# A change to a kernel

A Trainium2 kernel in raw Bass. Each change is traced through the code before it is run; then its result is given, and at the end why.

## The inputs

From the reference program:

~~~python
kernel_name = 'mk_macaron_d2_jaxref_r8_ec32c8'
~~~

The reference program's inputs, by name, type and shape:

~~~text
L0_attn_x: float32 [16, 256, 128]
L0_attn_Wq: float32 [128, 128]
L0_attn_Wk: float32 [128, 128]
L0_attn_Wv: float32 [128, 128]
L0_attn_Wbeta: float32 [16, 128]
L0_attn_bbeta: float32 [16]
L0_attn_Wmix: float32 [16, 128]
L0_attn_bmix: float32 [16]
L0_attn_Wgate: float32 [8, 128]
L0_attn_bgate: float32 [8]
L0_attn_Wout: float32 [128, 128]
L0_attn_bout: float32 [128]
L0_attn_ln_g: float32 [128]
L0_attn_ln_b: float32 [128]
L0_ffn_CB: float32 [128, 128]
L0_ffn_SCB: float32 [128]
L0_ffn_bias: float32 [128]
L1_attn_Wk: float32 [128, 128]
L1_attn_bk: float32 [128]
L1_attn_gk: float32 [128]
L1_attn_betak: float32 [128]
L1_attn_Wq: float32 [128, 128]
L1_attn_bq: float32 [128]
L1_attn_gq: float32 [128]
L1_attn_betaq: float32 [128]
L1_attn_Wv: float32 [128, 128]
L1_attn_bv: float32 [128]
L1_attn_gv: float32 [128]
L1_attn_betav: float32 [128]
L1_ffn_Wq: float32 [128, 128]
L1_ffn_bq: float32 [128]
L1_ffn_Wk: float32 [128, 128]
L1_ffn_bk: float32 [128]
L1_ffn_Wv: float32 [128, 128]
L1_ffn_bv: float32 [128]
L1_ffn_Wo: float32 [128, 128]
L1_ffn_bo: float32 [128]
L1_ffn_router_w: float32 [128, 1]
L1_ffn_router_b: float32 [1]
L1_ffn_W1: float32 [4, 128, 512]
L1_ffn_b1: float32 [4, 512]
L1_ffn_W2: float32 [4, 512, 128]
L1_ffn_b2: float32 [4, 128]
L1_ffn_ln1_g: float32 [128]
L1_ffn_ln1_b: float32 [128]
L1_ffn_ln2_g: float32 [128]
L1_ffn_ln2_b: float32 [128]
~~~

## The kernel

This version passes the check below. Parts that the changes do not touch are left out, as marked.

~~~python
from contextlib import ExitStack
import numpy as np
import concourse.bass as bass
from concourse import mybir
ALU = mybir.AluOpType
ACT = mybir.ActivationFunctionType
AX_X = mybir.AxisListType.X
F32 = mybir.dt.float32
BF16 = mybir.dt.bfloat16
I32 = mybir.dt.int32
P = 128
SEQS, T = 16, 256
TILES = SEQS * T // P
TP = 4
N = TP * P
PAIRS = TILES // TP
H0, J0, D0 = 8, 2, 16
HJ = H0 * J0
H1, D1 = 16, 8
FF, EXPERTS = 512, 4
CH = FF // P
SLOTS = 6
KROWS = SLOTS * D1 + 2
LN_EPS, DEN_EPS = 1e-5, 1e-6
PHASES = ("ffn", "linear", "ffn", "heads", "experts", "attn", "heads", "experts")
ROWS = ("scb", "qbias", "bmg", "bout", "lng", "lnb", "bv", "bo", "ln1g", "ln1b", "ln2g", "ln2b", "rw", "rb",
        "b2_0", "b2_1", "b2_2", "b2_3", "abk", "abq", "abv", "agk", "agq", "agv", "aek", "aeq", "aev", "decay")
ROW = {name: i for i, name in enumerate(ROWS)}
PACK = {}
# ... lines 30 to 35 left out
PACKED = _at
BETA_ROWS = (0, 64, 96)
def need(engine, sem, value):
    if not isinstance(value, int) or value > 0:
        engine.wait_ge(sem, value)
class Link:
    def __init__(self, engine, sem, index, per):
        self.engine, self.sem, self.start, self.per, self.k = engine, sem, index * per, per, 0
    def __call__(self, instruction):
        instruction.then_inc(self.sem, 1)
        self.k += 1
        need(self.engine, self.sem, self.start + self.k)
    def close(self):
        assert self.k == self.per, (self.k, self.per)
def over(ap, shape):
    return ap.to_broadcast(shape)
def program(nc, x, pack, rows, w1, w2, out):
    with ExitStack() as ctx:
        def sb(name, shape, dt=F32, scope=ctx):
            return scope.enter_context(nc.sbuf_tensor(name, shape, dt))
        def sem(name):
            return ctx.enter_context(nc.semaphore(name))
        bank = [ctx.enter_context(nc.psum_tensor(f"bank{i}", [P, 512], F32)) for i in range(8)]
        def tiles(b):
            return bank[b][:, :].rearrange("p (t c) -> p t c", t=TP)
        X = sb("X", [P, TILES, P])
        W = sb("W", [P, PACKED - HJ * P])
        R = sb("R", [P, len(ROWS), P])
# ... lines 64 to 69 left out
        mv = sb("mv", [P, TP, 2])
        ve = sb("ve", [P, TP])
        rs = sb("rs", [P, TP])
# ... lines 73 to 76 left out
        scr_q = nc.dram_tensor("scr_q", (2, SLOTS, P, T), BF16, kind="Internal").ap()
        scr_k = nc.dram_tensor("scr_k", (2, SLOTS, P, T), BF16, kind="Internal").ap()
        scr_m = nc.dram_tensor("scr_m", (2, 2, H1, T), BF16, kind="Internal").ap()
        LOADS = 3 + 2 * EXPERTS
        def wt(name):
            a, n = PACK[name]
            return W[:, a:a + n]
        def row(name):
            return R[:, ROW[name], :]
        def row4(name):
            return over(R[:, ROW[name]:ROW[name] + 1, :], [P, TP, P])
        with ExitStack() as early:
            FY = [sb(f"FY{i}", [P, TP, P], scope=early) for i in range(2)]
            FYT = [sb(f"FYT{i}", [P, N], scope=early) for i in range(2)]
            XB = [sb(f"XB{i}", [P, TP, P], scope=early) for i in range(2)]
            SEL = sb("SEL", [P, HJ, P], BF16, scope=early)
# ... lines 93 to 96 left out
            YT0 = sb("YT0", [P, N], scope=early)
            ex = sb("ex", [P, 2, N], scope=early)
            re = sb("re", [P, 2, N], scope=early)
            qf = sb("qf", [P, N], scope=early)
            kT = [sb(f"kT{i}", [P, N], scope=early) for i in range(2)]
            QX = [sb(f"QX{i}", [P, 2, H0, T], scope=early) for i in range(2)]
# ... lines 103 to 106 left out
            BT = sb("BT", [P, TP, P], scope=early)
            STK = [sb(f"STK{i}", [P, 2, 384], BF16, scope=early) for i in range(2)]
            MG = sb("MG", [P, TP, 40], scope=early)
            mx = sb("mx", [P, TP, H0], scope=early)
            E0 = sb("E0", [P, TP, 40], scope=early)
            E1 = sb("E1", [P, TP, 40], scope=early)
            SD = sb("SD", [P, TP, 32], scope=early)
            RD = sb("RD", [P, TP, 32], scope=early)
            WM = [sb(f"WM{i}", [P, TP, HJ], scope=early) for i in range(2)]
            VG = [sb(f"VG{i}", [P, TP, H0, 32], scope=early) for i in range(2)]
            DD0 = [sb(f"DD0_{i}", [P, 1024], scope=early) for i in range(2)]
            DD1 = [sb(f"DD1_{i}", [P, 512], scope=early) for i in range(2)]
            SS = [sb(f"SS{i}", [P, 768], scope=early) for i in range(2)]
            A0 = [sb(f"A0_{i}", [P, 4, T], scope=early) for i in range(2)]
            A1 = [sb(f"A1_{i}", [P, 4, P], scope=early) for i in range(2)]
            OT0 = [sb(f"OT0_{i}", [P, 4, T], scope=early) for i in range(2)]
            den = sb("den", [P, HJ], scope=early)
            rec = sb("rec", [P, HJ], scope=early)
            rw0 = sb("rw0", [P, HJ], scope=early)
            PR = sb("PR", [P, HJ, D0], scope=early)
            YO = sb("YO", [P, TP, P], scope=early)
            YOT = sb("YOT", [P, N], scope=early)
            HR = sb("HR", [P, TP, P], scope=early)
            HN = sb("HN", [P, TP, P], scope=early)
            HG = sb("HG", [P, TP, P], scope=early)
        late = ctx
        X1 = sb("X1", [P, TILES, P])
        QS = [sb(f"QS{i}", [P, 2, H1 // 2, T], BF16, scope=late) for i in range(2)]
        KS = [sb(f"KS{i}", [P, 2, H1 // 2, T], BF16, scope=late) for i in range(2)]
        V1 = [sb(f"V1_{i}", [P, TP, H1, 32], scope=late) for i in range(2)]
        VS = sb("VS", [P, TP, P], scope=late)
        PB = [sb(f"PB{i}", [P, 2, T], scope=late) for i in range(4)]
# ... lines 139 to 143 left out
        PQ = [sb(f"PQ_{i}", [P, 3, N], BF16, scope=late) for i in range(2)]
        OT1 = [sb(f"OT1_{i}", [P, 4, T], scope=late) for i in range(2)]
        NM = sb("NM", [P, TP, H1], scope=late)
        MH = [sb(f"MH{i}", [H1, 2, T], BF16, scope=late) for i in range(2)]
        ones = sb("ones", [2, H1 // 2 * T * 2], BF16, scope=late)
        rec1 = sb("rec1", [P, TP, H1], scope=late)
        AN = sb("AN", [P, TP, P], scope=late)
        ANT = sb("ANT", [P, N], scope=late)
        Z = sb("Z", [P, TP, P], scope=late)
        ZN = sb("ZN", [P, TP, P], scope=late)
        ZG = sb("ZG", [P, TP, P], scope=late)
        with ExitStack() as shared:
            XS = [sb(f"XS{i}", [P, TP, P], scope=shared) for i in range(2)]
            XT = [sb(f"XT{i}", [P, N], scope=shared) for i in range(2)]
            HB = [sb(f"HB{i}", [P, CH, N], scope=shared) for i in range(2)]
            YB = sb("YB", [P, TP, P], scope=shared)
            AC = Z
            KP = YB
            key = [sb(f"key{i}", [P, TP], scope=shared) for i in range(3)]
            kint = sb("kint", [P, TP], I32, scope=shared)
            MK = [sb(f"MK{i}", [P, EXPERTS, TP], scope=shared) for i in range(2)]
            EN = ZN
            EG = ZG
        with ExitStack() as shared:
            YV, YVT, kqT, PAT, PA, YX = Y1, YT1, qk32, qkr, OT1[0], (VS, Z)
            KQV = [sb(f"KQV{i}", [P, TP, 3, P], scope=shared) for i in range(2)]
            RAW = sb("RAW", [P, TP, 3, P], scope=shared)
# ... lines 171 to 209 left out
            e0 = sem("lin_e0")
# ... lines 211 to 217 left out
            s = sem("lin_s")
            scopied = sem("lin_scopied")
# ... lines 220 to 335 left out
        def token_stats(dve, src, st_, mv_, ve_, link, var_sem):
            for t in range(TP):
                last = dve.bn_stats(st_[:, t, :], src(t))
            link(last)
            dve.memset(tick[:, :], 0.0)
            for t in range(TP):
                last = dve.bn_aggr(mv_[:, t, :], st_[:, t, :])
            link(last)
            dve.tensor_scalar(ve_[:, :], mv_[:, :, 1], LN_EPS, None, ALU.add).then_inc(var_sem, 1)
        def token_norm(dve, src, dst, mv_, rs_):
            for t in range(TP):
                last = dve.tensor_scalar(dst(t), src(t), mv_[:, t, 0:1], rs_[:, t:t + 1], ALU.subtract, ALU.mult)
            return last
        def pairs(engine, step):
            with engine.Fori(0, PAIRS // 2) as it:
                step(it)
        def linear_steps(engine, step):
            step(-1, 1, True, False, False)
            step(0, 0, True, True, False)
            with engine.Fori(0, PAIRS // 2 - 1) as it:
                step(it * 2 + 1, 1, True, True, True)
                step(it * 2 + 2, 0, True, True, True)
            step(PAIRS - 1, 1, False, True, True)
            step(PAIRS, 0, False, False, True)
        def heads_steps(engine, step):
            step(-1, 1, True, False, False, False)
            step(0, 0, True, True, False, False)
            step(1, 1, True, True, True, True)
            with engine.Fori(0, PAIRS // 2 - 2) as it:
                step(it * 2 + 2, 0, True, True, True, True, True, True)
                step(it * 2 + 3, 1, True, True, True, True, True, True)
            step(PAIRS - 2, 0, True, True, True, True, True, True)
            step(PAIRS - 1, 1, False, True, True, True, True, True)
            step(PAIRS, 0, False, False, True, True, True, True)
            step(PAIRS + 1, 1, False, False, False, False, True, True)
        def attn_steps(engine, step):
            step(-2, 0, True, False, False)
            step(-1, 1, True, True, False)
            with engine.Fori(0, PAIRS // 2 - 1) as it:
                step(it * 2, 0, True, True, True)
                step(it * 2 + 1, 1, True, True, True)
            step(PAIRS - 2, 0, False, True, True)
            step(PAIRS - 1, 1, False, False, True)
        def run_phases(engine, phases):
            for name, run, xp in schedule:
                phases[name](run, xp)
# ... lines 382 to 396 left out
                def move_max(n, b, par):
                    written, loaded = (A.mwr0, A.mwr1)[b], (A.ml0, A.ml1)[b]
                    need(sp, (A.m0ev, A.m1ev)[b], n + (g8 + 1))
                    sp.dma_start(scr_m[b].rearrange("s h t -> h s t"), MH[b][:, :, :]).then_inc(written, 16)
                    need(sp, written, n * 16 + (16 * g8 + 16))
                    for a in range(2):
                        r = 64 * a + SLOTS * D1
                        sp.dma_start(QS[par][r:r + 2, b, :, :],
                                     scr_m[b].rearrange("s (g a) t -> a s g t", a=2)[a]).then_inc(loaded, 16)
                def load_parts(n, b, par):
                    for a in range(2):
                        for scr, dst in ((scr_q, QS), (scr_k, KS)):
                            sp.dma_start(dst[par][64 * a:64 * a + SLOTS * D1, b, :, :].rearrange("p g t -> p (g t)"),
                                         scr[b, :, 64 * a:64 * a + 64, :].rearrange("s (d g) t -> s d (g t)", d=D1)
                                         ).then_inc((A.qkl0, A.qkl1)[b], 16)
# ... lines 412 to 457 left out
        def _(pool):
            def power(var_sem, rstd_sem, count, ve_, rs_):
                need(pool, var_sem, count)
                pool.tensor_tensor(rs_[:, :], ve_[:, :], half[:, 0:ve_.shape[1]], ALU.pow).then_inc(rstd_sem, 1)
            def ffn(run, xp):
                def step(it):
                    n0 = it * 2
                    for b in range(2):
                        power(F.var, F.rstd, n0 + (8 * run + 1 + b), (ve, ve2)[b], (rs, rs2)[b])
                    for b in range(2):
                        need(pool, x_done, n0 + (8 * xp - 1 + b))
                        pool.tensor_tensor(XB[b][:, :, :], X[:, bass.ds((n0 + b) * TP, TP), :], row4("qbias"),
                                           ALU.add).then_inc(F.xb, 1)
                pairs(pool, step)
            def linear(run, xp):
                def step(n, par, pre, main, post):
                    if pre:
                        power(L.var, L.rstd, n + 2, ve, rs)
                    for i in range(8):
                        if post and i == 6:
                            power(L.var2, L.rstd2, n, ve2, rs2)
                        if post and i == 7:
                            need(pool, L.hn, n)
                            pool.tensor_tensor(HG[:, :, :], HN[:, :, :], row4("lng"), ALU.mult).then_inc(L.hg, 1)
                            need(pool, L.hg, n)
                            pool.tensor_tensor(HG[:, :, :], HG[:, :, :], row4("lnb"), ALU.add).then_inc(L.xd, 1)
                        if main:
                            j = n * 8 + i
                            need(pool, L.bcused, j * 3 + 3)
                            need(pool, L.scopied, j * 2 + 2)
                            need(pool, L.av, j - 1)
                            s = SS[i % 2][:, 512:768].rearrange("p (h o t) -> p h o t", h=2, o=1)
                            pool.tensor_tensor(A1[i % 2][:, :, :].rearrange("p (h j) t -> p h j t", h=2),
                                               DD1[i % 2][:, :].rearrange("p (h j t) -> p h j t", h=2, j=2),
                                               over(s, [P, 2, 2, P]), ALU.mult).then_inc(L.a1, 1)
                    if main:
                        need(pool, L.norm, n + 1)
                        need(pool, L.hr, n)
                        pool.tensor_tensor(YR0[:, :, :], Y0[par][:, :, :], row4("bout"), ALU.add).then_inc(L.yr, 1)
                linear_steps(pool, step)
            def heads(run, xp):
                g8 = 8 * run
                def step(n, par, pre, mx, att, prev, post=False, tail=False):
# ... lines 501 to 522 left out
                    if post:
                        need(pool, A.zn, c - 1)
                        pool.tensor_tensor(ZG[:, :, :], ZN[:, :, :], row4("ln1g"), ALU.mult).then_inc(A.zg, 1)
                        need(pool, A.zg, c - 1)
                        pool.tensor_tensor(X1[:, bass.ds((n - 2) * TP, TP), :], ZG[:, :, :], row4("ln1b"),
                                           ALU.add).then_inc(A.x1, 1)
                    if mx:
                        need(pool, A.norm, c + 1)
                        need(pool, A.z, c - 1)
                        pool.tensor_tensor(YR1[par][:, :, :], Y1[par][:, :, :], row4("bo"), ALU.add).then_inc(A.yr, 1)
                if run == 0:
                    need(pool, x_done, 8 * xp)
# ... lines 535 to 542 left out
            def experts(run, xp):
                def step(n, par, pre, main, post):
                    if post:
                        c = n + 8 * run
                        power(E.var, E.rstd, c, ve, rs)
                        need(pool, E.norm, c)
                        pool.tensor_tensor(EG[:, :, :], EN[:, :, :], row4("ln2g"), ALU.mult).then_inc(E.g, 1)
                        need(pool, E.g, c)
                        pool.tensor_tensor(EG[:, :, :], EG[:, :, :], row4("ln2b"), ALU.add).then_inc(E.b, 1)
                linear_steps(pool, step)
            def attn(run, xp):
                def rows3(name):
                    k = ROW[name]
                    return over(R[:, k:k + 3, :].rearrange("p (o k) c -> p o (k c)", o=1), [P, TP, 3 * P])
                def step(n, par, pre, mid, main):
# ... lines 558 to 560 left out
                    if mid:
                        need(pool, V.norm12, n + 2)
                        w = KQV[other][:, :, :, :].rearrange("p t k c -> p t (k c)")
                        pool.tensor_tensor(w, w, rows3("agk"), ALU.mult).then_inc(V.g, 1)
                        need(pool, V.g, n + 2)
                        pool.tensor_tensor(w, w, rows3("aek"), ALU.add).then_inc(V.kqv, 1)
# ... lines 567 to 585 left out
        def _(act):
            def ffn(run, xp):
                def step(it):
                    n0 = it * 2
                    for b in range(2):
                        need(act, F.turned, n0 + (8 * run + 1 + b))
                        act.activation(FYT[b][:, :], bank[b][:, :], ACT.Copy).then_inc(F.copied, 1)
                pairs(act, step)
            def linear(run, xp):
                hmask = wt("hmask")
                def step(n, par, pre, main, post):
                    other = 1 - par
                    for i in range(8):
                        if (main, pre)[i == 7]:
                            need(act, L.a0, n * 8 + i)
                            need(act, L.a1, n * 8 + i)
                            ss = SS[(i + 1) % 2]
                            need(act, L.s, n * 16 + (2 * i + 3))
                            act.activation(ss[:, 0:512], bank[2][:, :], ACT.Copy).then_inc(L.scopied, 1)
                            need(act, L.s, n * 16 + (2 * i + 4))
                            act.activation(ss[:, 512:768], bank[3][:, 0:T], ACT.Copy).then_inc(L.scopied, 1)
                        if (i == 0 and post) or (i == 4 and main):
                            done = n * 2 + i // 4 - 1
                            need(act, L.av, done * 4 + 4)
                            if i == 4:
                                need(act, L.pt, done * 2 - 2)
                            for h in range(2):
                                act.activation(OT0[1 - i // 4][:, 2 * h:2 * h + 2, :],
                                               bank[4 + h][:, :].rearrange("p (r t) -> p r t", r=2),
                                               ACT.Copy).then_inc(L.ocopied, 1)
                        if pre and i == 2:
                            need(act, L.turned, n + 2)
                            need(act, L.vmg, n + 1)
                            act.activation(YT0[:, :], bank[6][:, :], ACT.Copy).then_inc(L.copied, 1)
                        if pre and i == 3:
                            need(act, L.qf, n + 1)
                            for h, b in ((0, 7), (1, 6)):
                                need(act, L.qk, n * 2 + (3 + h))
                                act.activation(ex[:, h, :], bank[b][:, :], ACT.Exp).then_inc(L.exp4, 1)
                                act.activation(re[:, h, :], bank[b][:, :], ACT.Relu).then_inc(L.exp4, 1)
                        if i == 4:
                            if post:
                                need(act, L.yoT, n)
                                act.activation(YOT[:, :], bank[6][:, :], ACT.Copy).then_inc(L.yoc, 1)
                        if pre and i in (5, 6):
                            need(act, L.qf, n + 2)
                            for h in range(4 * (i - 5), 4 * (i - 5) + 4):
                                act.activation(QX[other][:, :, h, :], qf[:, :].rearrange("p (b t) -> p b t", b=2),
                                               ACT.Copy, scale=hmask[:, h:h + 1]).then_inc(L.qx, 1)
                        if pre and i == 4:
                            need(act, L.e0, n + 2)
                            act.activation(E1[:, :, :], E0[:, :, :], ACT.Exp).then_inc(L.e1, 1)
                        if pre and i == 6:
                            need(act, L.bT, n + 2)
                            bt = bank[7][:, :].rearrange("p (b t) -> p b t", b=2)
                            act.activation(STK[other][:, :, 1:T], bt[:, :, 1:T], ACT.Copy).then_inc(L.stk, 1)
                            act.activation(STK[other][:, :, T + 1:T + P], bt[:, :, P + 1:T],
                                           ACT.Copy).then_inc(L.stk, 1)
                linear_steps(act, step)
            def heads(run, xp):
                g8 = 8 * run
                def step(n, par, pre, mx, att, prev, post=False, tail=False):
                    c = n + g8
                    for i in range(32):
                        b, s = i // 16, i % 16
                        if att:
# ... lines 652 to 654 left out
                            act.activation(PB[i % 4][:, :, :], bank[i % 2][:, :].rearrange("p (k t) -> p k t", k=2),
                                           ACT.Exp).then_inc(A.e, 1)
                        if (i == 1 and tail) or (i == 17 and att):
                            blk = c * 2 + (-3 if i == 1 else -2)
# ... lines 659 to 682 left out
            def experts(run, xp):
                def load(n, par):
                    c = n + 8 * run
                    need(act, A.x1, c + 1)
                    need(act, E.acc, c * 4 - 7)
                    act.activation(XS[par][:, :, :], X1[:, bass.ds(n * TP, TP), :], ACT.Copy).then_inc(E.xs, 1)
                def step(n, par, pre, main, post):
                    c = n + 8 * run
# ... lines 691 to 730 left out
        def _(pe):
# ... lines 732 to 748 left out
            def linear(run, xp):
# ... lines 750 to 764 left out
                def decays(n, i, par, c):
                    b, s = i // 4, i % 4
                    need(pe, L.bcused, n * 24 + (3 * i + c - 1))
                    for k in range(2 if c < 2 else 4):
                        hj = 4 * s + 2 * c + k if c < 2 else 4 * s + k
                        o, w = (k * T, T) if c < 2 else (k * P, P)
                        last = pe.matmul(bank[(3 * i + c) % 2][:, o:o + w], SEL[:, hj, :],
                                         STK[par][:, b, 0:T] if c < 2 else STK[par][:, b, T:T + P],
                                         start=True, stop=True)
                    last.then_inc(L.bc, 1)
                def scores(n, i, par, u):
                    b, s = i // 4, i % 4
                    need(pe, L.scopied, n * 16 + (2 * i + u - 1))
                    q = QX[par][:, b, 2 * s:2 * s + 2, :]
                    k = b * T + u * P
                    pe.matmul(bank[2 + u][:, 0:(T if u else 2 * T)], kT[par][:, k:k + P], q[:, :, P:T] if u else q,
                              start=True, stop=True).then_inc(L.s, 1)
                def turn_sums(n, main, b):
                    for t in (2 * b, 2 * b + 1):
# ... lines 784 to 791 left out
                        for r in range(4):
                            last = pe.transpose(bank[6 + t % 2][:, r * P:(r + 1) * P],
                                                OT0[b][:, r, (t % 2) * P:(t % 2) * P + P], ident)
                        last.then_inc(L.pt, 1)
                def step(n, par, pre, main, post):
                    other = 1 - par
                    for i in range(8):
# ... lines 799 to 826 left out
                            last.then_inc(L.turned, 1)
                        if pre and i == 3:
                            need(pe, L.copied, n + 2)
                            need(pe, L.ptused, n * 4)
                            pe.matmul(bank[7][:, :], wt("q0"), YT0[:, :], start=True, stop=True).then_inc(L.qk, 1)
                            pe.matmul(bank[6][:, :], wt("k0"), YT0[:, :], start=True, stop=True).then_inc(L.qk, 1)
                        if i == 4:
                            if pre:
                                need(pe, L.exp4, n * 4 + 6)
                                for t in range(TP):
                                    last = pe.matmul(bank[7][:, 40 * t:40 * t + 40], YT0[:, t * P:(t + 1) * P],
                                                     W[:, vm0 + P:vm0 + 168], start=True, stop=True)
                                last.then_inc(L.mg, 1)
                            if post:
                                if pre:
                                    need(pe, L.exp4, n * 4 + 8)
                                need(pe, L.yo, n * 4)
                                for t in range(TP):
                                    last = pe.transpose(bank[6][:, t * P:(t + 1) * P], YO[:, t, :], ident)
                                last.then_inc(L.yoT, 1)
                        if post and i == 5:
                            if pre:
                                need(pe, L.e0, n + 2)
# ... lines 850 to 867 left out
            def heads(run, xp):
                g8 = 8 * run
                def rows_of(s):
                    return s % 2, s // 2
                def weigh(q, par, seq, b, s):
                    need(pe, A.e, q + 1)
                    if s % 8 == 0:
                        need(pe, A.ocopied, seq * 2 + (s // 8 - 1))
                    o = bank[4 + s // 8][32 * (s % 4):32 * (s % 4) + 32, (s // 4 % 2) * T:(s // 4 % 2) * T + T]
                    for kt in range(2):
                        last = pe.matmul(o, V1[par][:, 2 * b + kt, s, :], PB[s % 4][:, kt, :],
                                         start=(kt == 0), stop=(kt == 1))
                    last.then_inc(A.pv, 1)
                def step(n, par, pre, mx, att, prev, post=False, tail=False):
                    c = n + g8
                    other = 1 - par
                    for i in range(32):
# ... lines 885 to 922 left out
                        if post and 2 <= i < 6:
# ... lines 924 to 930 left out
                            for r in range(4):
                                last = pe.transpose(bank[6 + t % 2][:, r * P:(r + 1) * P],
                                                    OT1[t // 2][:, r, (t % 2) * P:(t % 2) * P + P], ident)
                            last.then_inc(A.pt, 1)
                        if pre and i == 7:
                            need(pe, A.norm, c + 2)
# ... lines 937 to 1058 left out
        def _(dve):
            def xs(n):
                return lambda t: X[:, bass.ds(n * TP + t, 1), :].rearrange("p o c -> p (o c)")
            def ffn(run, xp):
                def step(it):
# ... lines 1064 to 1068 left out
                    for b in range(2):
                        need(dve, F.rstd, n0 + (8 * run + 1 + b))
                        token_norm(dve, xs(n0 + b), lambda t, b=b: FY[b][:, t, :], (mv, mv2)[b],
                                   (rs, rs2)[b]).then_inc(F.norm, 1)
                    for b in range(2):
                        need(dve, F.mm, n0 + (8 * run + 1 + b))
                        need(dve, F.xb, n0 + (8 * run + 1 + b))
                        dve.tensor_tensor(X[:, bass.ds((n0 + b) * TP, TP), :], tiles(2 + b), XB[b][:, :, :],
                                          ALU.add).then_inc(x_done, 1)
                    link.close()
                pairs(dve, step)
            def linear(run, xp):
                def finish_tile(link, n, t, other):
                    ps = bank[6 + t % 2][:, :].rearrange("p (h e) -> p h e", e=32)
                    need(dve, L.pt, n * 4 + (t - 3))
                    link(dve.tensor_scalar(den[:, :], ps[:, :, D0], DEN_EPS, None, ALU.add))
                    link(dve.reciprocal(rec[:, :], den[:, :]))
                    link(dve.tensor_tensor(rw0[:, :], rec[:, :], WM[other][:, t, :], ALU.mult))
                    dve.tensor_tensor(PR[:, :, :], ps[:, :, 0:D0], over(rw0[:, :].unsqueeze(2), [P, HJ, D0]),
                                      ALU.mult).then_inc(L.ptused, 1)
                    need(dve, L.ptused, n * 4 + (t - 3))
                    pr = PR[:, :, :].rearrange("p (h j) e -> p h j e", j=J0)
                    dve.tensor_tensor(YO[:, t, :].rearrange("p (h e) -> p h e", e=D0), pr[:, :, 0, :],
                                      pr[:, :, 1, :], ALU.add).then_inc(L.yo, 1)
                def slot(n, i):
                    j = n * 8 + i
                    need(dve, L.a0, j - 1)
                    for c in range(3):
                        if c == 2:
                            need(dve, L.bcused, j * 3 + 2)
                            need(dve, L.scopied, j * 2 + 1)
                            need(dve, L.av, j - 1)
                            s = SS[i % 2][:, 0:512].rearrange("p (h o t) -> p h o t", h=2, o=1)
                            dve.tensor_tensor(A0[i % 2][:, :, :].rearrange("p (h j) t -> p h j t", h=2),
                                              DD0[i % 2][:, :].rearrange("p (h j t) -> p h j t", h=2, j=2),
                                              over(s, [P, 2, 2, T]), ALU.mult).then_inc(L.a0, 1)
                            need(dve, L.a1, j - 1)
                        need(dve, L.bc, j * 3 + (c + 1))
                        dst = DD0[i % 2][:, 512 * c:512 * c + 512] if c < 2 else DD1[i % 2][:, :]
                        dve.tensor_tensor_scan(dst, bank[(3 * i + c) % 2][:, :], (I0 if c < 2 else I1)[:, :], 0.0,
                                               ALU.mult, ALU.add).then_inc(L.bcused, 1)
                def step(n, par, pre, main, post):
                    other = 1 - par
                    if pre:
                        link_ln, link_beta = Link(dve, L.link_ln, n + 1, 2), Link(dve, L.link_beta, n + 1, 7)
                        link_gate = Link(dve, L.link_gate, n + 1, 4)
                    if post:
                        link_post, link_out = Link(dve, L.link_post, n - 1, 12), Link(dve, L.link_out, n - 1, 2)
                    for i in range(8):
                        if pre and i == 0:
                            need(dve, x_done, n + (8 * xp - 6))
                            token_stats(dve, xs(n + 1), st, mv, ve, link_ln, L.var)
                        if main:
                            slot(n, i)
                        if pre and i == 1:
                            need(dve, L.rstd, n + 2)
                            need(dve, L.yr, n)
                            token_norm(dve, xs(n + 1), lambda t: Y0[other][:, t, :], mv, rs).then_inc(L.norm, 1)
                        if post and i in (0, 1):
                            for t in (2 * i, 2 * i + 1):
                                finish_tile(link_post, n, t, other)
                        if pre and i == 4:
                            need(dve, L.qx, n * 8 + 8)
                            need(dve, L.exp4, n * 4 + 6)
                            dve.scalar_tensor_tensor(out=qf[:, :], in0=ex[:, 0, :], scalar=1.0, in1=re[:, 0, :],
                                                     op0=ALU.min, op1=ALU.add)
                            need(dve, L.exp4, n * 4 + 8)
                            dve.scalar_tensor_tensor(out=kT[other][:, :], in0=ex[:, 1, :], scalar=1.0,
                                                     in1=re[:, 1, :], op0=ALU.min, op1=ALU.add).then_inc(L.qf, 1)
                        if pre and i == 4:
                            need(dve, L.mg, n + 2)
                            r = ROW["bmg"]
                            link_gate(dve.tensor_tensor(MG[:, :, :],
                                                        bank[7][:, 0:TP * 40].rearrange("p (t c) -> p t c", t=TP),
                                                        over(R[:, r:r + 1, 0:40], [P, TP, 40]), ALU.add))
                            mix = MG[:, :, 0:HJ].rearrange("p t (h j) -> p t h j", j=J0)
                            link_gate(dve.tensor_tensor(mx[:, :, :], mix[:, :, :, 0], mix[:, :, :, 1], ALU.max))
                            dve.tensor_tensor(E0[:, :, 0:HJ].rearrange("p t (h j) -> p t h j", j=J0), mix,
                                              over(mx[:, :, :].unsqueeze(3), [P, TP, H0, J0]), ALU.subtract)
                            dve.tensor_scalar(E0[:, :, HJ:40], MG[:, :, HJ:40], -1.0, None,
                                              ALU.mult).then_inc(L.e0, 1)
                        if pre and i == 5:
                            need(dve, L.e1, n + 2)
                            e = E1[:, :, 0:HJ].rearrange("p t (h j) -> p t h j", j=J0)
                            dve.tensor_tensor(SD[:, :, 0:H0], e[:, :, :, 0], e[:, :, :, 1], ALU.add)
                            link_gate(dve.tensor_scalar(SD[:, :, H0:32], E1[:, :, HJ:40], 1.0, None, ALU.add))
                            link_gate(dve.reciprocal(RD[:, :, :], SD[:, :, :]))
                            dve.tensor_tensor(WM[other][:, :, :].rearrange("p t (h j) -> p t h j", j=J0), e,
                                              over(RD[:, :, 0:H0].unsqueeze(3), [P, TP, H0, J0]), ALU.mult)
                            r = ROW["decay"]
                            link_beta(dve.tensor_tensor(bE[:, :, :], RD[:, :, HJ:32],
                                                        over(R[:, r:r + 1, 0:HJ], [P, TP, HJ]), ALU.mult))
                            link_beta(dve.tensor_scalar(bE[:, :, :], bE[:, :, :], 0.9999, None, ALU.min))
                            link_beta(dve.tensor_copy(part[0][:, :, :], bE[:, :, :]))
                            link_beta(dve.tensor_tensor(bR[:, :, :], bE[:, :, :], part[0][:, :, :], ALU.subtract))
                            link_beta(dve.tensor_copy(part[1][:, :, :], bR[:, :, :]))
                            link_beta(dve.tensor_tensor(bE[:, :, :], bR[:, :, :], part[1][:, :, :], ALU.subtract))
                            link_beta(dve.tensor_copy(part[2][:, :, :], bE[:, :, :]))
                            for k, c in enumerate(BETA_ROWS):
                                last = dve.tensor_copy(BT[:, :, c:c + HJ], part[k][:, :, :])
                            last.then_inc(L.bt, 1)
# ... lines 1170 to 1176 left out
                        if post and i == 6:
                            need(dve, L.rstd2, n)
                            token_norm(dve, lambda t: HR[:, t, :], lambda t: HN[:, t, :], mv2, rs2).then_inc(L.hn, 1)
                        if pre and i == 7:
                            need(dve, L.vmg, n + 2)
                            dve.tensor_tensor(VG[other][:, :, :, 0:D0],
                                              tiles(6).rearrange("p t (h e) -> p t h e", e=D0),
                                              over(RD[:, :, H0:HJ].unsqueeze(3), [P, TP, H0, D0]), ALU.mult)
                            dve.tensor_copy(VG[other][:, :, :, D0], RD[:, :, H0:HJ]).then_inc(L.v_used, 1)
                            link_gate.close()
                    if pre:
# ... lines 1188 to 1195 left out
            def heads(run, xp):
                g8 = 8 * run
                SCALE = float(D1) ** -0.5
                def split_max(c, b):
                    index, evacuated, written, free = ((2 * c, A.m0ev, A.mwr0, c), (2 * c + 1, A.m1ev, A.mwr1, c))[b]
                    need(dve, (A.m0T, A.m1T)[b], c + 1)
                    need(dve, written, free * 16)
                    link = Link(dve, A.link_m, index, 1)
                    ps = bank[6 + b][0:H1, 0:T]
                    link(dve.tensor_copy(MH[b][:, 0, :], ps))
                    dve.tensor_tensor(MH[b][:, 1, :], ps, MH[b][:, 0, :], ALU.subtract).then_inc(evacuated, 1)
                def step(n, par, pre, mx, att, prev, post=False, tail=False):
                    c = n + g8
                    other = 1 - par
                    for i in range(32):
# ... lines 1211 to 1225 left out
                        if pre and i == 2:
                            need(dve, A.rstd, c + 2)
                            need(dve, A.yr, c)
                            token_norm(dve, xs(n + 1), lambda t: Y1[other][:, t, :], mv, rs).then_inc(A.norm, 1)
                        if post and 3 <= i < 7:
                            t = i - 3
# ... lines 1232 to 1236 left out
                            dve.tensor_tensor(AN[:, t, :].rearrange("p (h e) -> p h e", e=D1), ps[:, :, 0:D1],
                                              over(rec1[:, t, :].unsqueeze(2), [P, H1, D1]),
                                              ALU.mult).then_inc(A.norm1, 1)
                        if pre and i == 11:
                            need(dve, A.q, c + 2)
                            need(dve, A.r1, c * 2 + 2)
                            dve.tensor_scalar(qk32[0][:, :], bank[6][:, :], wt("bq")[:, 0:1], SCALE, ALU.add,
                                              ALU.mult).then_inc(A.qev, 1)
                        if pre and i == 12:
                            need(dve, A.qev, c + 2)
# ... lines 1247 to 1263 left out
                        if post and i == 18:
                            need(dve, A.rstd2, c - 1)
                            token_norm(dve, lambda t: Z[:, t, :], lambda t: ZN[:, t, :], mv2, rs2).then_inc(A.zn, 1)
                        if mx and i == 19:
                            split_max(c, 0)
                heads_steps(dve, step)
            def experts(run, xp):
                def gather(n, par, e):
                    c = n + 8 * run
                    need(dve, E.acc, c * 4 + e)
                    need(dve, E.y, c * 4 + (e + 1))
                    dve.tensor_tensor(YB[:, :, :], tiles(4 + e % 2), row4(f"b2_{e}"), ALU.add).then_inc(E.yused, 1)
                    need(dve, E.yused, c * 4 + (e + 1))
                    for t in range(TP):
                        last = dve.scalar_tensor_tensor(out=AC[:, t, :], in0=YB[:, t, :],
                                                        scalar=MK[par][:, e, t:t + 1],
                                                        in1=(AC if e else XS[par])[:, t, :], op0=ALU.mult,
                                                        op1=ALU.add)
                    last.then_inc(E.acc, 1)
# ... lines 1283 to 1404 left out
    def put(name, value):
        at, n = PACK[name]
        pack[:, at:at + n] = np.asarray(value).reshape(P, n)
# ... lines 1408 to 1448 left out
def kernel(**inputs):
    import concourse.bacc as _bacc
    from concourse.bass_utils import run_bass_kernel_spmd as _run
    nc = _bacc.Bacc("TRN2", target_bir_lowering=False, num_devices=1)
    arrays = {k: np.ascontiguousarray(v) for k, v in _lay_out(inputs).items()}
    args = [nc.dram_tensor(k, v.shape, F32, kind="ExternalInput").ap() for k, v in arrays.items()]
    out = nc.dram_tensor("out_0", (SEQS * T, P), F32, kind="ExternalOutput").ap()
    program(nc, *args, out)
    r = _run(nc, [arrays], core_ids=[0])
    return np.asarray(r.results[0]["out_0"]).reshape(SEQS, T, P)
~~~

## The check

Each version is built for the chip and then run in the instruction-level simulator with its race detector on. The run must end, and the outputs must be finite and agree with the reference within bounds. A version can fail by a data race, a semaphore race, a deadlock, NaN or inf, wrong values, a read of memory that it has not written, or a refusal by the build. The simulator fills memory that was never written with NaN and refuses most reads of bytes that still belong to an earlier tile.

## Change 1, to the kernel above

~~~diff
--- before.py
+++ after.py
@@ -120,10 +120,10 @@
             A0 = [sb(f"A0_{i}", [P, 4, T], scope=early) for i in range(2)]
             A1 = [sb(f"A1_{i}", [P, 4, P], scope=early) for i in range(2)]
             OT0 = [sb(f"OT0_{i}", [P, 4, T], scope=early) for i in range(2)]
-            den = sb("den", [P, HJ], scope=early)
-            rec = sb("rec", [P, HJ], scope=early)
-            rw0 = sb("rw0", [P, HJ], scope=early)
-            PR = sb("PR", [P, HJ, D0], scope=early)
+            den = sb("den", [P, 2, HJ], scope=early)
+            rec = sb("rec", [P, 2, HJ], scope=early)
+            rw0 = sb("rw0", [P, 2, HJ], scope=early)
+            PR = sb("PR", [P, 2, HJ, D0], scope=early)
             YO = sb("YO", [P, TP, P], scope=early)
             YOT = sb("YOT", [P, N], scope=early)
             HR = sb("HR", [P, TP, P], scope=early)
@@ -623,6 +623,9 @@
                                 need(act, L.qk, n * 2 + (3 + h))
                                 act.activation(ex[:, h, :], bank[b][:, :], ACT.Exp).then_inc(L.exp4, 1)
                                 act.activation(re[:, h, :], bank[b][:, :], ACT.Relu).then_inc(L.exp4, 1)
+                        if pre and i == 3:
+                            need(act, L.e0, n + 2)
+                            act.activation(E1[:, :, :], E0[:, :, :], ACT.Exp).then_inc(L.e1, 1)
                         if i == 4:
                             if post:
                                 need(act, L.yoT, n)
@@ -632,9 +635,6 @@
                             for h in range(4 * (i - 5), 4 * (i - 5) + 4):
                                 act.activation(QX[other][:, :, h, :], qf[:, :].rearrange("p (b t) -> p b t", b=2),
                                                ACT.Copy, scale=hmask[:, h:h + 1]).then_inc(L.qx, 1)
-                        if pre and i == 4:
-                            need(act, L.e0, n + 2)
-                            act.activation(E1[:, :, :], E0[:, :, :], ACT.Exp).then_inc(L.e1, 1)
                         if pre and i == 6:
                             need(act, L.bT, n + 2)
                             bt = bank[7][:, :].rearrange("p (b t) -> p b t", b=2)
@@ -830,17 +830,16 @@
                             need(pe, L.ptused, n * 4)
                             pe.matmul(bank[7][:, :], wt("q0"), YT0[:, :], start=True, stop=True).then_inc(L.qk, 1)
                             pe.matmul(bank[6][:, :], wt("k0"), YT0[:, :], start=True, stop=True).then_inc(L.qk, 1)
+                            need(pe, L.e0, n + 1)
+                            for t in range(TP):
+                                last = pe.matmul(bank[3][:, T + 40 * t:T + 40 * t + 40], YT0[:, t * P:(t + 1) * P],
+                                                 W[:, vm0 + P:vm0 + 168], start=True, stop=True)
+                            last.then_inc(L.mg, 1)
                         if i == 4:
-                            if pre:
-                                need(pe, L.exp4, n * 4 + 6)
-                                for t in range(TP):
-                                    last = pe.matmul(bank[7][:, 40 * t:40 * t + 40], YT0[:, t * P:(t + 1) * P],
-                                                     W[:, vm0 + P:vm0 + 168], start=True, stop=True)
-                                last.then_inc(L.mg, 1)
                             if post:
                                 if pre:
                                     need(pe, L.exp4, n * 4 + 8)
-                                need(pe, L.yo, n * 4)
+                                need(pe, L.yo, n * 2)
                                 for t in range(TP):
                                     last = pe.transpose(bank[6][:, t * P:(t + 1) * P], YO[:, t, :], ident)
                                 last.then_inc(L.yoT, 1)
@@ -1078,18 +1077,22 @@
                     link.close()
                 pairs(dve, step)
             def linear(run, xp):
-                def finish_tile(link, n, t, other):
-                    ps = bank[6 + t % 2][:, :].rearrange("p (h e) -> p h e", e=32)
-                    need(dve, L.pt, n * 4 + (t - 3))
-                    link(dve.tensor_scalar(den[:, :], ps[:, :, D0], DEN_EPS, None, ALU.add))
-                    link(dve.reciprocal(rec[:, :], den[:, :]))
-                    link(dve.tensor_tensor(rw0[:, :], rec[:, :], WM[other][:, t, :], ALU.mult))
-                    dve.tensor_tensor(PR[:, :, :], ps[:, :, 0:D0], over(rw0[:, :].unsqueeze(2), [P, HJ, D0]),
-                                      ALU.mult).then_inc(L.ptused, 1)
-                    need(dve, L.ptused, n * 4 + (t - 3))
-                    pr = PR[:, :, :].rearrange("p (h j) e -> p h j e", j=J0)
-                    dve.tensor_tensor(YO[:, t, :].rearrange("p (h e) -> p h e", e=D0), pr[:, :, 0, :],
-                                      pr[:, :, 1, :], ALU.add).then_inc(L.yo, 1)
+                def finish_tiles(link, n, b, other):
+                    ps = [bank[6 + u][:, :].rearrange("p (h e) -> p h e", e=32) for u in range(2)]
+                    for u in range(2):
+                        need(dve, L.pt, n * 4 + (2 * b + u - 3))
+                        last = dve.tensor_scalar(den[:, u, :], ps[u][:, :, D0], DEN_EPS, None, ALU.add)
+                    link(last)
+                    link(dve.reciprocal(rec[:, :, :], den[:, :, :]))
+                    link(dve.tensor_tensor(rw0[:, :, :], rec[:, :, :], WM[other][:, 2 * b:2 * b + 2, :], ALU.mult))
+                    for u in range(2):
+                        dve.tensor_tensor(PR[:, u, :, :], ps[u][:, :, 0:D0],
+                                          over(rw0[:, u, :].unsqueeze(2), [P, HJ, D0]),
+                                          ALU.mult).then_inc(L.ptused, 1)
+                    need(dve, L.ptused, n * 4 + (2 * b - 2))
+                    pr = PR[:, :, :, :].rearrange("p u (h j) e -> p (u h) j e", j=J0)
+                    dve.tensor_tensor(YO[:, 2 * b:2 * b + 2, :].rearrange("p u (h e) -> p (u h) e", e=D0),
+                                      pr[:, :, 0, :], pr[:, :, 1, :], ALU.add).then_inc(L.yo, 1)
                 def slot(n, i):
                     j = n * 8 + i
                     need(dve, L.a0, j - 1)
@@ -1113,7 +1116,7 @@
                         link_ln, link_beta = Link(dve, L.link_ln, n + 1, 2), Link(dve, L.link_beta, n + 1, 7)
                         link_gate = Link(dve, L.link_gate, n + 1, 4)
                     if post:
-                        link_post, link_out = Link(dve, L.link_post, n - 1, 12), Link(dve, L.link_out, n - 1, 2)
+                        link_post, link_out = Link(dve, L.link_post, n - 1, 6), Link(dve, L.link_out, n - 1, 2)
                     for i in range(8):
                         if pre and i == 0:
                             need(dve, x_done, n + (8 * xp - 6))
@@ -1125,8 +1128,7 @@
                             need(dve, L.yr, n)
                             token_norm(dve, xs(n + 1), lambda t: Y0[other][:, t, :], mv, rs).then_inc(L.norm, 1)
                         if post and i in (0, 1):
-                            for t in (2 * i, 2 * i + 1):
-                                finish_tile(link_post, n, t, other)
+                            finish_tiles(link_post, n, i, other)
                         if pre and i == 4:
                             need(dve, L.qx, n * 8 + 8)
                             need(dve, L.exp4, n * 4 + 6)
@@ -1135,11 +1137,11 @@
                             need(dve, L.exp4, n * 4 + 8)
                             dve.scalar_tensor_tensor(out=kT[other][:, :], in0=ex[:, 1, :], scalar=1.0,
                                                      in1=re[:, 1, :], op0=ALU.min, op1=ALU.add).then_inc(L.qf, 1)
-                        if pre and i == 4:
+                        if pre and i == 3:
                             need(dve, L.mg, n + 2)
                             r = ROW["bmg"]
                             link_gate(dve.tensor_tensor(MG[:, :, :],
-                                                        bank[7][:, 0:TP * 40].rearrange("p (t c) -> p t c", t=TP),
+                                                        bank[3][:, T:T + TP * 40].rearrange("p (t c) -> p t c", t=TP),
                                                         over(R[:, r:r + 1, 0:40], [P, TP, 40]), ALU.add))
                             mix = MG[:, :, 0:HJ].rearrange("p t (h j) -> p t h j", j=J0)
                             link_gate(dve.tensor_tensor(mx[:, :, :], mix[:, :, :, 0], mix[:, :, :, 1], ALU.max))
@@ -1147,7 +1149,7 @@
                                               over(mx[:, :, :].unsqueeze(3), [P, TP, H0, J0]), ALU.subtract)
                             dve.tensor_scalar(E0[:, :, HJ:40], MG[:, :, HJ:40], -1.0, None,
                                               ALU.mult).then_inc(L.e0, 1)
-                        if pre and i == 5:
+                        if pre and i == 4:
                             need(dve, L.e1, n + 2)
                             e = E1[:, :, 0:HJ].rearrange("p t (h j) -> p t h j", j=J0)
                             dve.tensor_tensor(SD[:, :, 0:H0], e[:, :, :, 0], e[:, :, :, 1], ALU.add)
@@ -1160,6 +1162,7 @@
                                                         over(R[:, r:r + 1, 0:HJ], [P, TP, HJ]), ALU.mult))
                             link_beta(dve.tensor_scalar(bE[:, :, :], bE[:, :, :], 0.9999, None, ALU.min))
                             link_beta(dve.tensor_copy(part[0][:, :, :], bE[:, :, :]))
+                        if pre and i == 5:
                             link_beta(dve.tensor_tensor(bR[:, :, :], bE[:, :, :], part[0][:, :, :], ALU.subtract))
                             link_beta(dve.tensor_copy(part[1][:, :, :], bR[:, :, :]))
                             link_beta(dve.tensor_tensor(bE[:, :, :], bR[:, :, :], part[1][:, :, :], ALU.subtract))
~~~

### Trace

1. The hunks in order.
- `den`, `rec`, `rw0`, `PR` gain a dimension of 2. Growth per partition is 3·64 + 1024 = 1216 bytes, in the `early` scope.
- ACT: the E1 Exp with its wait on `L.e0` moves from i == 4 to the end of i == 3.
- PE: the four gate matmuls move from i == 4, bank 7 columns 0..159, to i == 3, bank 3 columns 256..415. The wait `L.exp4 >= n*4+6` goes and `L.e0 >= n+1` comes. The `L.yo` wait becomes `n*2`.
- DVE: `finish_tile` becomes `finish_tiles`, with two `ptused` and one `yo` per call; `link_post` per becomes 6.
- DVE: the MG/E0 block moves from i == 4 to i == 3 and reads bank 3. The E1 block moves from 5 to 4, and its tail stays at 5.

2. Counts in `finish_tiles`. `link` is called 3 times per call, over two calls: 6, matching per = 6. `Link(..., n - 1, 6)` has start (n-1)*6, and post begins at n = 1, so start is 0. `L.ptused` still rises 4 per step. After call b of step n the total is (n-1)*4 + 2b + 2 = n*4 + 2b - 2, which matches the wait. `L.yo` rises 2 per step, so n*2 after step n; the PE wait `L.yo >= n*2` is exact. The `L.pt` wait for b, u is n*4 + 2b + u - 3, the old t formula with t = 2b+u.

3. Is PE able to supply both `pt` of a pair before any `ptused`? `turn_sums` handles t = 2b and 2b+1 into banks 6 and 7; its waits lie in the left-out lines 784 to 791. Tile t uses bank 6 + t%2, so tile 1 needs only that bank 7 be free. A sensible wait there is `ptused` for tile t-2, giving n*4 + t - 5 or so, met by the prior pair. If it waited for tile t-1 the old double bank would be pointless; the line is unseen and no fault rests on it. The next pair t = 2, 3 waits at most for tiles 0, 1, both consumed before call b = 1.

4. Hazards within DVE for the merged tiles. The two den writes are disjoint; only the last carries an increment, and the `link` wait follows it. Does the last one's completion cover the first? Other passing lines use the same shape, such as `for t in range(TP): last = dve.bn_stats(...)` and `link(last)`; the skill calls the VectorE queue strict FIFO. So the first den write is complete when the second increments. PR reuse: call b = 1 writes PR after call b = 0's YO op reads it. That is a write after a read in FIFO order on one engine, and three link waits follow that YO op.

5. Shapes. `"p u (h j) e -> p (u h) j e"` on PR: u stride 256, h stride 32, h count 8, so (u h) merges with stride 32, count 16. YO `[:, 2b:2b+2, :]` to `p (u h) e`: u stride 128, h stride 16, 8 heads, merging to 16 by 16. `pr[:, :, 0, :]` is [P, 16, 16]. Equal. `WM[other][:, 2b:2b+2, :]` is [P, 2, 16], equal to `rec`.

6. The YO reader. PE transposes YO at i == 4 after all `yo`. YO is rewritten next step at i == 0; the `pt` wait of step n+1 follows PE's `yoT` in queue order, as PE's `turn_sums` transposes come after it. MATMULs complete in program order per the skill, so `pt` implies the YO reads ended.

7. Bank 3 columns. Scores with u = 1 write `bank[2 + u][:, 0:(T if u else 2 * T)]`, so bank 3 columns 0..255 with start=True. Gate uses 256..415, disjoint bytes. Accumulation bits: every one of these matmuls is a single start/stop, so clearing the bank's bits harms no open group. The 40-column outputs each fit in the 512-column bank: 256 + 160 = 416.

8. Does a bank 3 access by one engine overlap another's? ACT reads `bank[3][:, 0:T]` for slot scores, after `L.s >= n*16 + 2i+4`. PE writes the gate in bank 3 at i == 3. The skill says any two engines on the same bank and quadrant at once raise `PSUM_COLLISION`, even at disjoint columns. What orders the gate matmuls against ACT's copy of bank 3? The PE gate follows `need(pe, L.exp4...)`-type waits: `need(pe, L.copied, n + 2)` and `need(pe, L.ptused, n * 4)`, then `need(pe, L.e0, n + 1)`.

9. The ACT order there: ACT at index i waits `L.s >= n*16+2i+4`, whose offset means ACT's loop i copies slot i+1 (SS[(i+1)%2]). ACT at i == 2 copies slot 3's bank 3, then does `if pre and i == 2` YT0 copy with `L.copied`. So `copied >= n+2` means the slot 3 copy of bank 3 has completed, ACT being FIFO. At i == 3, ACT copies slot 4 from banks 2 and 3, after PE issues scores for slot 4. Where PE issues scores(4, u=1) relative to the gate lies in lines 799 to 826.

10. If PE issues slot i+1's scores at its loop i, before the gate at i == 3, then the sequence is: scores(4, u=0), scores(4, u=1) into bank 3 with `L.s` inc, then q0, k0, gate into bank 3. ACT wakes on `L.s >= n*16+10` and reads `bank[3][:, 0:T]` while PE writes bank 3 columns 256..415. Between them the printed lines have PE wait only for `copied`, `ptused`, `e0 >= n+1`. `copied >= n+2` is signalled by ACT before its slot 4 copy. Nothing printed makes PE wait for that copy, `L.scopied >= n*16+10`.

11. Is that issue order indicated by printed lines? `scores` waits `need(pe, L.scopied, n * 16 + (2 * i + u - 1))`: for slot 4, u = 1 needs 8, slot 3's two copies. ACT's condition `(main, pre)[i == 7]` copies slot i+1 at loop i, with i == 7 copying the next step's slot 0 under pre. Before `L.e1` at ACT i == 3 comes that slot 4 copy, and ACT's i == 3 `L.qk` waits follow it as well. So ACT needs scores(4) before it reaches the exps; PE's i == 4 `exp4 >= n*4+8` wait requires those exps, so scores(4) must be issued by then, during i == 3 or earlier, either ahead of or just after the gate.

12. Case scores after the gate in i == 3: the printed text after the gate goes straight to `if i == 4`, so scores for slot 4 could come only at the head of i == 4, before the post wait. Either way: in that case the gate write is before scores(4) and after slot 3's copy, so PE against ACT is clean, but DVE's MG read of `bank[3][:, T:T + TP * 40]` waits only on `L.mg`, while scores(4) writes and ACT's copy touch bank 3. PE's scores(4, u=1) waits `scopied` only, not `e0 >= n+2`. So DVE reading against PE writing bank 3 is unordered in that case.

13. And in the first case, DVE's MG read follows `L.mg`, while ACT's slot 4 copy of bank 3 may be running. DVE reaches MG after `slot(n, 3)`. ACT against DVE on one bank is also a collision by the skill, reads against reads included.

14. Does the passing code itself treat disjoint columns in a bank as safe? `exp4 >= n*4+6` guarded bank 7 against ACT's exp and relu over the same columns, a true overlap. No printed pair shows two engines in one bank at disjoint columns. The check names its race detector, and a bank conflict counts as a race. Whether it flags disjoint columns is less certain, but the skill's rule covers them.

15. The remaining waits. E0's prior reader: E1 of the earlier step, passed by `e1`. `need(pe, L.e0, n+1)`: at n = -1 it is 0; it guards the previous MG read of bank 3. Deadlock: DVE i == 3 MG waits `mg`, PE waits `copied`, ACT i == 2; ACT's exps need `L.qf >= n+1` and `qk`; E1 at ACT i == 3 needs `e0` from DVE i == 3, whose slot(n, 3) needs only copies already made. DVE i == 4 `qf` needs `exp4`, emitted earlier on ACT. DVE slot(n, 4) needs the first slot 4 copy, before E1. No cycle. RD is now rewritten at i == 4 after the prior VG read on the same queue at 7; WM[other] is rewritten after `finish_tiles` at 0 and 1. YT0's readers precede the next copy. `part` and BT keep their order.

16. Weighing: counts, shapes and progress close. What stays open is bank 3, now shared by gate writes, DVE's MG read, score writes and ACT's copy, with no printed wait between the gate side and the score side in either placement. The forecast is a data race as a PSUM bank conflict; the residual doubt is whether disjoint columns are flagged and what lines 799 to 826 hold.

Verdict before the run: it fails with a data race (chance of passing: 42 in 100).

### Result

The version failed with a data race.

~~~text
PsumBankConflict: PSUM bank conflict (core 0): PE WRITE(bank3) and the earlier Activation READ(bank3) both use PSUM bank 3, partitions 0-31, and nothing orders them: the earlier instruction is Activation instruction #35 and engine PE is only synchronized with Activation instructions through #33.
Prior Instruction I-1707 : ACT Activation wait:S[lin_s]>=10 out=[dt.float32@SS0_set+512:[[768, 128], [1, 256]]] in=[dt.float32@bank3_set:[[512, 128], [1, 256]], 0, 1, 0] func=ActivationFunctionType.Copy  update:S[lin_scopied]++1
Current Instruction I-4875 :  PE Matmult wait:S[lin_e0]>=1 out=[dt.float32@bank3_set+256:[[512, 128], [1, 40]]] in=[dt.float32@W_set+512:[[1730, 128], [1, 40]], dt.float32@YT0_set:[[512, 128], [1, 128]]] start_tensor_calc=True stop_tensor_calc=True tile_size=(128, 128) tile_position=(0, 0) 
~~~

## Trying a fix

Step 10 found it: Activation #35 is slot 4's bank 3 copy (lin_s>=10), while the gate matmul carries lin_e0>=1 and PE knows Activation only through #33. Step 13's unordered DVE read of MG against ACT's slot 4 copy is mended too.

~~~diff
--- before.py
+++ after.py
@@ -776,4 +776,6 @@
                     b, s = i // 4, i % 4
                     need(pe, L.scopied, n * 16 + (2 * i + u - 1))
+                    if i == 5 and u == 1 and (not isinstance(n, int) or n < PAIRS - 1):
+                        need(pe, L.e0, n + 2)
                     q = QX[par][:, b, 2 * s:2 * s + 2, :]
                     k = b * T + u * P
@@ -832,4 +834,5 @@
                             pe.matmul(bank[6][:, :], wt("k0"), YT0[:, :], start=True, stop=True).then_inc(L.qk, 1)
                             need(pe, L.e0, n + 1)
+                            need(pe, L.scopied, n * 16 + 10)
                             for t in range(TP):
                                 last = pe.matmul(bank[3][:, T + 40 * t:T + 40 * t + 40], YT0[:, t * P:(t + 1) * P],
~~~

The gate now follows slot 4's two copies, and slot 5's bank 3 scores follow the MG read; ACT's slot 5 copy follows those scores. The last main step, which has no gate, is exempt. Progress needs slot 3's decays to be issued before slot 5's scores, which is likely. The earlier `e0` no longer implies that bank 6's exps are done, so a left-out PE write there could race. Chance of passing: 72 in 100.

The patched version passed the check.

The run confirms that the two waits together pass; neither was tried alone, and the patched version was not run on a chip. It cures the fault and keeps the gate early in bank 3. Given up is one overlap: the gate with slot 4's copies. That slot 3's decays come early enough was a guess at left-out lines; the run ended without deadlock, and the feared bank 6 race was not reported.

## Why change 1 failed

The deciding rule is in the message and in the Trainium skill's PSUM page: two engines that access one bank and quadrant at the same time collide even at disjoint columns. Before the change the gate had bank 7, written after `need(pe, L.exp4, n * 4 + 6)`, so ACT's Exp and Relu of that bank had finished, and DVE read it after `L.mg`. On a chip an overlap raises `PSUM_COLLISION` and can corrupt the read, so a chip is exposed too.

The trace in hindsight. The forecast was right. Step 10 decided it, and step 9 holds: `L.copied` precedes the slot 4 copy. The issue order in steps 10 to 12 rested on left-out lines; the message confirms the first placement, and step 12's other placement falls away. Step 14's doubt whether the detector "flags disjoint columns" is settled: it does. Step 13's DVE read of bank 3 against ACT was not reported by a run; the patched version orders it after ACT's slot 4 copy through the gate's `L.scopied` wait and `L.mg`. Step 3's guess at the `turn_sums` wait stays unseen.

To carry over. When a matmul output moves into spare columns of a PSUM bank that other engines read, check that it is ordered against every access by another engine to that bank and quadrant, not only against accesses to the same columns.
